# A change to a kernel

A Trainium2 kernel in raw Bass. Each change is traced through the code before it is run; then its result is given, and at the end why.

## The inputs

From the reference program:

~~~python
kernel_name = 'mk_macaron_d1_jaxref_r4_7e7b45'
_drawn_inputs = setup_inputs
def setup_inputs(seed: int=0):
    np.random.seed(seed)
    _w = jnp.asarray
    def _L0_attn_setup():
        import jax, jax.numpy as jnp
        import numpy as np
        DT = 0.01
        DAMP_MIN = 0.0005
        BATCH, SEQ, D_IN, N_STATE = (16, 512, 256, 128)
        key = jax.random.key(seed)
        k1, k2, k3, k4, k5 = jax.random.split(key, 5)
        u = jax.random.normal(k1, (BATCH, SEQ, D_IN), jnp.float32)
        A_real = jnp.minimum(jax.random.normal(k2, (N_STATE,), jnp.float32) * 0.1 - DAMP_MIN, -DAMP_MIN)
        A_imag = jax.random.normal(k3, (N_STATE,), jnp.float32)
        B = jax.random.normal(k4, (N_STATE, D_IN), jnp.float32) * 0.02
        C = jax.random.normal(k5, (D_IN, N_STATE), jnp.float32) * 0.02
        return {'u': u, 'A_real': A_real, 'A_imag': A_imag, 'B': B, 'C': C}
    _L0_attn_in = _L0_attn_setup()
    def _L0_ffn_setup():
        import jax, jax.numpy as jnp
        import numpy as np
        B, S, D, E, F = (2, 512, 256, 8, 1024)
        key = jax.random.key(seed)
        ks = jax.random.split(key, 4)
        return {'hidden_states': jax.random.normal(ks[0], (B, S, D), dtype=jnp.float32), 'Wr': jax.random.normal(ks[1], (D, E), dtype=jnp.float32) * (1.0 / np.sqrt(D)), 'W1': jax.random.normal(ks[2], (E, D, F), dtype=jnp.float32) * (1.0 / np.sqrt(D)), 'b1': jnp.zeros((E, F), dtype=jnp.float32), 'W2': jax.random.normal(ks[3], (E, F, D), dtype=jnp.float32) * (1.0 / np.sqrt(F)), 'b2': jnp.zeros((E, D), dtype=jnp.float32)}
    _L0_ffn_in = _L0_ffn_setup()
    _d = {'L0_attn_u': _L0_attn_in['u'], 'L0_attn_A_real': _L0_attn_in['A_real'], 'L0_attn_A_imag': _L0_attn_in['A_imag'], 'L0_attn_B': _L0_attn_in['B'], 'L0_attn_C': _L0_attn_in['C'], 'L0_ffn_Wr': _L0_ffn_in['Wr'], 'L0_ffn_W1': _L0_ffn_in['W1'], 'L0_ffn_b1': _L0_ffn_in['b1'], 'L0_ffn_W2': _L0_ffn_in['W2'], 'L0_ffn_b2': _L0_ffn_in['b2']}
    _x0 = _d['L0_attn_u']
    _d['L0_attn_u'] = jax.random.normal(jax.random.fold_in(jax.random.key(seed), 1), (1, 4096, 256), dtype=_x0.dtype)
    del _x0
    return _d
def setup_inputs(seed=0):
    import zlib
    import numpy as np
    out = dict(_drawn_inputs(seed))
    spreads = {'L0_ffn_b1': (0.0, 0.279), 'L0_ffn_b2': (0.0, 0.1)}
    factors = {}
    for name, (base, spread) in spreads.items():
        noise = np.random.default_rng([zlib.crc32(name.encode()), seed]).standard_normal(out[name].shape)
        drawn = base * np.exp(spread * noise) if base else spread * noise
        out[name] = jnp.asarray(drawn.astype(out[name].dtype))
    for name, factor in factors.items():
        out[name] = (out[name] * factor).astype(out[name].dtype)
    return out
~~~

## The kernel

This version passes the check below. Parts that the changes do not touch are left out, as marked.

~~~python
from contextlib import ExitStack
import concourse.bass as bass
from concourse import mybir
F32 = mybir.dt.float32
F16 = mybir.dt.float16
BF16 = mybir.dt.bfloat16
I32 = mybir.dt.int32
U32 = mybir.dt.uint32
U8 = mybir.dt.uint8
ALU = mybir.AluOpType
ACT = mybir.ActivationFunctionType
AX = mybir.AxisListType.X
ABSMAX = bass.bass_isa.ReduceOp.absmax
P = 128
T = 4096
D = 256
DC = D // P
E = 8
F = 1024
FC = F // P
N = 128
NJ = T // P
CH = 512
CT = CH // P
NC = T // CH
NT = NJ + E - 1
# ... lines 27 to 29 left out
DT = 0.01
BIG = 8192.0
SX = 2.0 ** 10
TOP = 2.0 ** 14
HB = float(D)
EXPONENT = 0x7F800000
# ... lines 36 to 41 stand in the diff
    engine.wait_ge(sem, value)
    if not isinstance(value, int):
        engine.sem_inc(held, 1)
def tile(turn, k):
    turn, k = turn + k // RING, k % RING
    return turn * RING + k, k, turn
def over_tiles(engine, step):
    for k in range(RING):
        step(0, k)
    with engine.Fori(1, TURNS) as it:
        for k in range(RING):
# ... lines 53 to 58 stand in the diff
    def __init__(self, engine, sem, held=None):
        self.engine, self.sem, self.held = engine, sem, held
        self.n = 0
        self.turns = 0
    def link(self, instruction):
# ... lines 64 to 77 stand in the diff
    x2_dram = nc.dram_tensor("x_after_ssm", [T, D], F32, kind="Internal").ap()
    ctx = ExitStack()
    with ctx:
        def sb(name, shape, dt=F32):
# ... lines 82 to 95 stand in the diff
        tid = sb("tid", [P, NJ])
        mhalf = sb("mhalf", [P, CT])
        wr = sb("wr", [P, DC, E])
        bt = sb("bt", [P, DC, N])
        ct = sb("ct", [P, D])
        b1t = sb("b1t", [P, E * FC])
        ev = sb("ev", [P, 24])
        turn = sb("turn", [P, 2, CH])
        back = sb("back", [P, 2, CH])
        rho = sb("rho", [P, 1])
        state = sb("state", [P, 2])
        wmax2 = sb("wmax2", [P, 2, 2])
        wall2 = sb("wall2", [P, 2, 2])
        b1max = sb("b1max", [P, E])
        b1all = sb("b1all", [P, E])
        wall = sb("wall", [P, 2 * E])
        wpow = sb("wpow", [P, 2 * E])
        wscale = sb("wscale", [P, 2 * E])
        hpow = sb("hpow", [P, E])
        hscale = sb("hscale", [P, E])
        inv1 = sb("inv1", [P, E])
        inv2 = sb("inv2", [P, E])
        logits = sb("logits", [P, NJ, E])
        nmean = sb("nmean", [P, NJ])
        rstd = sb("rstd", [P, NJ])
        halfp = sb("halfp", [P, NJ])
# ... lines 122 to 144 stand in the diff
        sval = view(8192, NJ, 4, NT)
        onerow = [view(13312 + k * GR * P, GR, P) for k in range(2)]
        rt = [view(14336 + 256 * k, E * NJ) for k in range(6)]
        hb = [view(k * 1024, FC, P) for k in range(2)]
# ... lines 149 to 154 left out
        xs = [view(k * CT * D, CT, D) for k in range(4)]
        uns = [view(4096 + k * CT * D, CT, D) for k in range(2)]
        uts = view(6144, DC, CH)
        xn3 = [view(7168 + k * CT * D, CT, D) for k in range(2)]
# ... lines 159 to 161 left out
        aa = view(12288, 2, CH)
        hr = [view(13312 + k * CH, CH) for k in range(2)]
        recf = sb("recf", [P, RING, 3])
        gidx = sb("gidx", [P, RING], I32)
        sidx = sb("sidx", [P, RING], I32)
# ... lines 167 to 174 stand in the diff
        wload = [sem(f"wload{k}") for k in range(4)]
# ... lines 176 to 179 left out
        dve_chain = sem("dve_chain")
        pool_chain = sem("pool_chain")
        pool_held, act_held, dve_held = sem("pool_held"), sem("act_held"), sem("dve_held")
# ... lines 183 to 194 stand in the diff
        w_hi = sem("w_hi")
        w_ws = sem("w_ws")
        w_lo = sem("w_lo")
        b1_max = sem("b1_max")
        b1_all = sem("b1_all")
        inv_done = sem("inv_done")
        S = {}
        for ph in (1, 2):
            S[ph] = {k: sem(f"{k}_{ph}") for k in (
                "diff exps onehot counts pos row rowused sorted_sb b2in rec sidx xn turned "
                "xt_hi xt m1 gelu h_hi hsplit m2 o_chain o").split()}
            S[ph]["gath"] = [sem(f"gath{k}_{ph}") for k in range(RING)]
# ... lines 207 to 209 left out
        s_stats, s_un, s_ut, s_uts, s_g, s_in, s_hr, s_y, s_x2, s_st3, s_xn3, s_t3, s_xt3, s_lg, s_lgsb = (
            sem(n) for n in ("s_stats s_un s_ut s_uts s_g s_in s_hr s_y s_x2 s_st3 s_xn3 s_t3 s_xt3 s_lg "
                             "s_lgsb").split())
        W1 = A["L0_ffn_W1"].rearrange("e (c p) f -> e p c f", p=P)
        W2 = A["L0_ffn_W2"].rearrange("e (c p) d -> e p c d", p=P)
        u_chunks = u.rearrange("(n i p) d -> n p i d", p=P, i=CT)
        x1_chunks = x1_dram.rearrange("(n i p) d -> n p i d", p=P, i=CT)
        x2_chunks = x2_dram.rearrange("(n i p) d -> n p i d", p=P, i=CT)
        ENTRY = NC // 2
        def in_slot(k):
            return len(range(k, NT, RING))
        def later(it):
            return not (isinstance(it, int) and it == 0)
# ... lines 223 to 235 stand in the diff
        araw = sb("araw", [P, 2])
        NPAR = 6
        block = ctx.enter_context(nc.Block())
        @block.sync
        def _(sp):
            sp.dma_start(araw[:, 0:1], A["L0_attn_A_real"].unsqueeze(1)).then_inc(par_in, 16)
            sp.dma_start(araw[:, 1:2], A["L0_attn_A_imag"].unsqueeze(1)).then_inc(par_in, 16)
            sp.dma_start(braw, A["L0_attn_B"]).then_inc(par_in, 16)
# ... lines 244 to 261 stand in the diff
                    sp.wait_ge(w_lo, 2 * E)
                sp.dma_start(b2b, A["L0_ffn_b2"].rearrange("e d -> (e d)").partition_broadcast(P)) \
                    .then_inc(S[ph]["b2in"], 16)
            load_b2(1)
            for k in range(RING):
                sp.wait_ge(S[1]["scat"][k], 16 * in_slot(k))
            for c in range(NC):
                if c >= 4:
                    sp.wait_ge(s_store[c % 4], 16 * (c // 4))
                    sp.wait_ge(s_xn3, c - 3)
                sp.dma_start(xs[c % 4], x1_chunks[c]).then_inc(sx[c % 4], 16)
                if c >= 3:
                    sp.wait_ge(s_x2, c - 2)
                    sp.dma_start(x2_chunks[c - 3], xs[(c - 3) % 4]).then_inc(s_store[(c - 3) % 4], 16)
            for c in range(NC - 3, NC):
                sp.wait_ge(s_x2, c + 1)
                sp.dma_start(x2_chunks[c], xs[c % 4]).then_inc(s_store[c % 4], 16)
            load_b2(2)
            for k in range(RING):
                sp.wait_ge(S[2]["scat"][k], 16 * in_slot(k))
        @block.gpsimd
        def _(pool):
            chain = Chain(pool, pool_chain, pool_held)
            pool.iota(iota_i[:], [[1, P]], base=0, channel_multiplier=0).then_inc(iota_done, 1)
# ... lines 286 to 316 stand in the diff
                hold(pool, pool_held, s["sorted_sb"], 1)
                if ph == 2:
                    for k in range(4):
                        hold(pool, pool_held, s_store[k], 16 * (NC // 4))
                else:
                    hold(pool, pool_held, w_lo, 2 * E)
                def fetch(turn, k):
# ... lines 324 to 326 left out
                    pool.tensor_copy(recf[:, k, :], sortf[:, at(q, 1), :].squeeze(1)).then_inc(s["rec"], 1)
# ... lines 328 to 346 left out
                def step(turn, k):
                    q = tile(turn, k)[0]
                    if has(q, AHEAD):
                        norm(turn, k - AHEAD)
                    if has(q, RING):
                        scatter(turn, k - RING)
                    fetch(turn, k)
# ... lines 354 to 356 left out
                    norm(TURNS, k)
# ... lines 358 to 392 stand in the diff
                act.activation(rt[1], rt[0], ACT.Exp).then_inc(s["exps"], 1)
                act.wait_ge(s["sorted_sb"], 1)
                act.wait_ge(inv_done, 1)
                def step(turn, k):
                    q, k, turn = tile(turn, k)
                    e = act.value_load(eid[0:1, at(q, 1)], min_val=0, max_val=E - 1)
                    for half in range(2):
                        act.wait_ge(s["m1"], q * 2 + half + 1)
                        if half == 0 and (not isinstance(q, int) or q >= 2):
                            act.wait_ge(s["hsplit"], q * 2 - 2)
                        for f in range(half * 4, half * 4 + 4):
                            src = bank[2 * (k % 2) + half][:, (f % 4) * P:(f % 4 + 1) * P]
                            last = act.activation(hb[k % 2][:, f, :], src, ACT.Gelu,
                                                  bias=b1t[:, bass.ds(e * FC + f, 1)], scale=inv1[:, bass.ds(e, 1)])
                        last.then_inc(s["gelu"], 1)
                over_tiles(act, step)
# ... lines 409 to 414 stand in the diff
                    for d in range(DC):
                        last = act.copy(uts[:, d, :], bank[d][:])
# ... lines 417 to 422 stand in the diff
                    for d in range(DC):
                        last = act.copy(xt3[:, d, :], bank[2 + d][:])
                    last.then_inc(s_xt3, 1)
            ffn(2)
        @block.vector
        def _(dve):
            chain = Chain(dve, dve_chain, dve_held)
            link = chain.link
            dve.wait_ge(iota_done, 2)
# ... lines 432 to 530 stand in the diff
                ej = lambda a: a.rearrange("p (e j) -> p e j", e=E)
# ... lines 532 to 534 left out
                first = rt[5][:, NJ:2 * NJ]
# ... lines 536 to 540 left out
                dve.tensor_tensor(je(rt[0]), logits[:], over_e(top), ALU.subtract).then_inc(s["diff"], 1)
                link(dve.tensor_tensor(je(rt[2]), logits[:], over_e(top), ALU.is_equal))
                link(dve.tensor_tensor(je(rt[2]), je(rt[2]), rev[:].unsqueeze(1).to_broadcast([P, NJ, E]), ALU.mult))
                link(dve.tensor_reduce(first, je(rt[2]), AX, ALU.max))
# ... lines 545 to 550 stand in the diff
                dve.tensor_scalar(halfp[:], halfp[:], 0.5, None, ALU.mult)
                dve.wait_ge(s["counts"], 1)
                link(dve.tensor_copy(rt[2], bank[5][:, 256:512]))
# ... lines 554 to 601 left out
            def ffn(ph):
# ... lines 603 to 631 left out
                def result(turn, k):
# ... lines 633 to 645 left out
                    dve.scalar_tensor_tensor(o, o, recf[:, k, 2:3], xg[k], ALU.mult, ALU.add).then_inc(s["o"], 1)
                def step(turn, k):
                    q = tile(turn, k)[0]
                    if not isinstance(q, int) or q + 2 < NT:
                        split_x(turn, k + 2)
                    if not isinstance(q, int) or q + 1 < NT:
                        split_h(turn, k + 1)
                    result(turn, k)
                split_x(0, 0)
                split_x(0, 1)
                split_h(0, 0)
# ... lines 657 to 668 stand in the diff
                    dve.wait_ge(s_g, b + 1)
# ... lines 670 to 687 left out
                    dve.tensor_tensor(hr[b % 2], aa[:, 0, :], aa[:, 1, :], ALU.subtract).then_inc(s_hr, 1)
                    dve.wait_ge(s_hr, b + 1)
                if 2 <= c <= NC + 1:
                    b = c - 2
                    dve.wait_ge(s_y, b + 1)
                    for h in range(2):
                        rows = xs[b % 4][:, 2 * h:2 * h + 2, :]
                        last = dve.tensor_tensor(rows, rows, bank[6 + h][:].rearrange("p (i d) -> p i d", d=D), ALU.add)
# ... lines 696 to 708 stand in the diff
            dve.wait_ge(s_lgsb, NC)
# ... lines 710 to 712 left out
        def _(pe):
            pe.wait_ge(const_done, 1)
            pe.wait_ge(par_in, 16 * NPAR)
# ... lines 716 to 718 left out
            pe.transpose(bank[5][:, 0:E * FC], b1raw, ident[0:E * FC, 0:E * FC]).then_inc(par_t, 1)
            def turn_rows(src, banks, done):
                for d in range(DC):
                    for i in range(CT):
                        last = pe.transpose(banks[d][:, i * P:(i + 1) * P], src[:, i, d * P:(d + 1) * P], ident[:])
                last.then_inc(done, 1)
            def route_logits(src, dst, done):
                for i in range(CT):
                    for d in range(DC):
# ... lines 728 to 749 stand in the diff
                    pe.wait_ge(s["row"], g + 1)
                    for i in range(GR):
                        j = GR * g + i
                        last = pe.matmul(bank[4][:, 0:4 * NT], onerow[g % 2][:, i, :],
                                         sval[:, j, :, :].rearrange("p a b -> p (a b)"),
                                         start=(j == 0), stop=(j == NJ - 1))
                    last.then_inc(s["rowused"], 1)
                pe.wait_ge(s["sorted_sb"], 1)
            def ffn(ph):
                s = S[ph]
                def turn_tile(turn, k):
# ... lines 761 to 764 left out
                    for d in range(DC):
                        last = pe.transpose(bank[6 + k % 2][:, d * P:(d + 1) * P], xng[k % 2][:, d * P:(d + 1) * P],
                                            ident[:])
# ... lines 768 to 774 stand in the diff
                    for half in range(2):
                        acc = bank[2 * (k % 2) + half]
# ... lines 777 to 783 stand in the diff
                            n = 0
                            for wpart in range(2):
                                for d in range(DC):
# ... lines 787 to 790 left out
                        last.then_inc(s["m1"], 1)
                def product2(turn, k, w):
                    q, k, turn = tile(turn, k)
                    acc = bank[4 + k % 2]
                    if has(q, 2):
                        pe.wait_ge(s["o"], q - 1)
# ... lines 797 to 803 stand in the diff
                        pe.matmul(acc[:], hs[k % 2][:, 0, f, :], rhs, start=(f == 0), stop=False)
                        last = pe.matmul(acc[:, 0:D], hs[k % 2][:, 1, f, :], rhs[:, 0:D], start=False, stop=(f == FC - 1))
                    last.then_inc(s["m2"], 1)
                def step(turn, k):
                    q = tile(turn, k)[0]
                    w = expert(q)
                    if not isinstance(q, int) or q + 1 < NT:
                        w_next = expert(q + 1)
                    if not isinstance(q, int) or q + 2 < NT:
                        turn_tile(turn, k + 2)
                    if not isinstance(q, int) or q + 1 < NT:
                        product1(turn, k + 1, w_next)
                    product2(turn, k, w)
# ... lines 817 to 867 left out
~~~

## The check

Each version is built for the chip and then run in the instruction-level simulator with its race detector on. The run must end, and the outputs must be finite and agree with the reference within bounds. A version can fail by a data race, a semaphore race, a deadlock, NaN or inf, wrong values, a read of memory that it has not written, or a refusal by the build. The simulator fills memory that was never written with NaN and refuses most reads of bytes that still belong to an earlier tile.

## Change 1, to the kernel above

~~~diff
--- before.py
+++ after.py
@@ -36,6 +36,7 @@
 TINY = 1e-30
 WE = DC * F
 WB = 2 * WE * 2
+LAG = 4
 TURNS = NT // RING
 AHEAD = 2
 def hold(engine, held, sem, value):
@@ -53,6 +54,11 @@
             step(it, k)
     for k in range(NT - TURNS * RING):
         step(TURNS, k)
+def chunk(turn, k):
+    turn, k = turn + k // 2, k % 2
+    return turn * 2 + k, k, turn
+def before(q, end):
+    return not isinstance(q, int) or q < end
 def has(q, n):
     return not isinstance(q, int) or q >= n
 class Chain:
@@ -64,14 +70,19 @@
         instruction.then_inc(self.sem, 1)
         self.n += 1
         hold(self.engine, self.held, self.sem, self.turns + self.n)
-    def loop(self, turns, body):
+    def over_chunks(self, step):
         start = self.n
-        body(0)
-        per = self.n - start
-        with self.engine.Fori(1, turns) as it:
-            self.turns, self.n = it * per, start
-            body(it)
-        self.turns, self.n = 0, start + per * turns
+        step(0, 0)
+        step(0, 1)
+        first = self.n - start
+        with self.engine.Fori(1, NC // 2 - 1) as it:
+            self.turns, self.n = it * first, start
+            step(it, 0)
+            step(it, 1)
+            assert self.n - start == first
+        self.turns, self.n = 0, start + first * (NC // 2 - 1)
+        step(NC // 2 - 1, 0)
+        step(NC // 2 - 1, 1)
 def macaron(nc, A):
     u, out = A["L0_attn_u"][0], A["out"][0]
     x1_dram = nc.dram_tensor("x_after_ffn1", [T, D], F32, kind="Internal").ap()
@@ -82,14 +93,14 @@
             return ctx.enter_context(nc.sbuf_tensor(name, shape, dt))
         def sem(name):
             return ctx.enter_context(nc.semaphore(name))
-        w1s = sb("w1s", [P, E * WB], U8)
-        w2s = sb("w2s", [P, E * WB], U8)
+        ARENA = 15872
+        big = sb("weights_arena", [P, 2 * E * WB + 4 * ARENA], U8)
         iota_r = sb("iota_r", [P, P])
         part = sb("part", [P, 1])
         part_i = sb("part_i", [P, 1], I32)
         iota_i = sb("iota_i", [P, P], I32)
         ident = sb("ident", [P, P])
-        before = sb("before", [P, P], BF16)
+        earlier = sb("earlier", [P, P], BF16)
         ones = sb("ones", [P, P], BF16)
         one = sb("one", [P, 1])
         rev = sb("rev", [P, E])
@@ -122,23 +133,18 @@
         sortf = sb("sortf", [P, NT, 3])
         sorti = sb("sorti", [P, NT, 2], I32)
         eid = sb("eid", [P, NT], I32)
-        ARENA = 15872
-        arena = sb("arena", [P, ARENA])
         def view(at, *shape, dt=F32):
             size = 1
             for s in shape:
                 size *= s
             words = size // 2 if dt is F16 else size
             assert at + words <= ARENA
-            a = arena[:, at:at + words]
-            if dt is not F32:
-                a = a.bitcast(dt)
+            a = big[:, 2 * E * WB + 4 * at:2 * E * WB + 4 * (at + words)].bitcast(dt)
             names = "abcd"[:len(shape)]
             if len(shape) == 1:
                 return a
             return a.rearrange("p (" + " ".join(names) + ") -> p " + " ".join(names),
                                **{n: s for n, s in zip(names, shape)})
-        stage = [view(k * WE, WE) for k in range(4)]
         xc = [view(8192 + k * CT * D, CT, D) for k in range(2)]
         xnc = [view(10240 + k * CT * D, CT, D) for k in range(2)]
         xtc = view(12288, DC, CH)
@@ -167,8 +173,9 @@
         stats = sb("stats", [P, 4, CT, 6])
         mv = sb("mv", [P, 4, CT, 2])
         ve = sb("ve", [P, 4, CT])
-        nm = sb("nm", [P, 4, CT])
-        rs = sb("rs", [P, 4, CT])
+        nm = sb("nm", [P, 2, CT])
+        rs = sb("rs", [P, 2, CT])
+        nb = sb("nb", [P, 4, CT])
         bank = [ctx.enter_context(nc.psum_tensor(f"bank{k}", [P, 512], F32)) for k in range(8)]
         par_in = sem("par_in")
         xload = [sem(f"xload{k}") for k in range(2)]
@@ -183,12 +190,14 @@
         rho_in = sem("rho_in")
         rho_out = sem("rho_out")
         a_stats = sem("a_stats")
+        a_nb = sem("a_nb")
+        s_nb = sem("s_nb")
+        s_nb3 = sem("s_nb3")
         a_xn = sem("a_xn")
         a_t = sem("a_t")
         a_xt = sem("a_xt")
         a_lg = sem("a_lg")
         a_lgsb = sem("a_lgsb")
-        a_rstd = sem("a_rstd")
         w_max = sem("w_max")
         w_all = sem("w_all")
         w_sc = sem("w_sc")
@@ -223,13 +232,15 @@
         def at(q, n):
             return bass.ds(q * n, n)
         def weight_parts(e, which):
+            a = big[:, bass.ds(e * (2 * WB) + which * WB, WB)].bitcast(F16)
             if which == 0:
-                a = w1s[:, bass.ds(e * WB, WB)].bitcast(F16).rearrange("p (h w) -> p h w", h=2)
+                a = a.rearrange("p (h w) -> p h w", h=2)
             else:
-                a = w2s[:, bass.ds(e * WB, WB)].bitcast(F16).rearrange("p (f h d) -> p h f d", f=FC, h=2)
+                a = a.rearrange("p (f h d) -> p h f d", f=FC, h=2)
             return a[:, 0], a[:, 1]
-        def staged(b):
-            return stage[b] if b % 2 == 0 else stage[b].rearrange("p (f d) -> p f d", f=FC)
+        def raw(e, which):
+            a = big[:, bass.ds(e * (2 * WB) + (which + LAG) * WB, WB)].bitcast(F32)
+            return a if which == 0 else a.rearrange("p (f d) -> p f d", f=FC)
         braw = view(14336, D)
         craw = view(14592, DC, N)
         b1raw = view(14848, P)[0:E * FC]
@@ -244,18 +255,27 @@
             sp.dma_start(craw, A["L0_attn_C"].rearrange("(c p) n -> p c n", p=P)).then_inc(par_in, 16)
             sp.dma_start(wr[:], A["L0_ffn_Wr"].rearrange("(c p) e -> p c e", p=P)).then_inc(par_in, 16)
             sp.dma_start(b1raw, A["L0_ffn_b1"].rearrange("e (c p) -> (e c) p", p=P)).then_inc(par_in, 16)
-            def entry(it):
-                for k in range(2):
-                    if later(it):
-                        sp.wait_ge(a_xn, 2 * it - 1 + k)
-                    sp.dma_start(xc[k], u_chunks[bass.ds(it * 2 + k, 1)].squeeze(0)).then_inc(xload[k], 16)
-                    for b in (2 * k, 2 * k + 1):
-                        if later(it):
-                            sp.wait_ge(w_lo, 4 * it - 3 + b)
-                        src = (W1 if b % 2 == 0 else W2)[bass.ds(it * 2 + k, 1)].squeeze(0)
-                        dst = stage[b].rearrange("p (c f) -> p c f", c=DC if b % 2 == 0 else FC)
-                        sp.dma_start(dst, src).then_inc(wload[b], 16)
-            Chain(sp, None).loop(ENTRY, entry)
+            def load_x(turn, k):
+                c, k, turn = chunk(turn, k)
+                if has(c, 2):
+                    sp.wait_ge(a_xn, c - 1)
+                sp.dma_start(xc[k], u_chunks[bass.ds(c, 1)].squeeze(0)).then_inc(xload[k], 16)
+            def load_weights(turn, k):
+                e, k, turn = chunk(turn, k)
+                for which, W in enumerate((W1, W2)):
+                    sp.dma_start(big[:, bass.ds(e * (2 * WB) + (which + LAG) * WB, WB)].bitcast(F32)
+                                 .rearrange("p (c f) -> p c f", c=W.shape[2]),
+                                 W[bass.ds(e, 1)].squeeze(0)).then_inc(wload[2 * k + which], 16)
+            def entry(turn, k):
+                c = chunk(turn, k)[0]
+                if before(c, NC - 1):
+                    load_weights(turn, k + 1)
+                if before(c, NC - 2):
+                    load_x(turn, k + 2)
+            load_x(0, 0)
+            load_weights(0, 0)
+            load_x(0, 1)
+            Chain(sp, None).over_chunks(entry)
             def load_b2(ph):
                 sp.wait_ge(S[ph]["sorted_sb"], 1)
                 if ph == 1:
@@ -286,31 +306,34 @@
             pool.iota(part_i[:], [[0, 1]], base=0, channel_multiplier=1).then_inc(iota_done, 1)
             pool.memset(mhalf[:], -0.5).then_inc(iota_done, 1)
             hold(pool, pool_held, iota_done, 3)
-            hold(pool, pool_held, rho_in, 1)
-            pool.tensor_tensor(ev[:, 13:14], ev[:, 12:13], mhalf[:, 0:1], ALU.pow).then_inc(rho_out, 1)
-            def normalise(k, src, dst, stats_ready, n, done):
-                hold(pool, pool_held, stats_ready, n)
-                chain.link(pool.tensor_tensor(rs[:, k, :], ve[:, k, :], mhalf[:], ALU.pow))
-                for i in range(CT):
-                    last = pool.tensor_scalar(dst[:, i, :], src[:, i, :], nm[:, k, i:i + 1], rs[:, k, i:i + 1],
-                                              ALU.add, ALU.mult)
-                last.then_inc(done, 1)
-            def entry(it):
-                for k in range(2):
-                    if later(it):
-                        hold(pool, pool_held, a_t, 2 * it - 1 + k)
-                        hold(pool, pool_held, a_rstd, 2 * it - 1 + k)
-                    normalise(k, xc[k], xnc[k], a_stats, it * 2 + k + 1, a_xn)
-                    hold(pool, pool_held, w_max, it * 4 + 2 * k + 2)
-                    pool.partition_all_reduce(wall2[:, k, :], wmax2[:, k, :], P, ABSMAX) \
-                        .then_inc(w_all, 1)
-                    for b in (2 * k, 2 * k + 1):
-                        hold(pool, pool_held, w_ws, it * 4 + b + 1)
-                        hi, lo = weight_parts(it * 2 + k, b % 2)
-                        pool.tensor_tensor(lo, staged(b), hi, ALU.subtract).then_inc(w_lo, 1)
-            chain.loop(ENTRY, entry)
+            def inv_std(slot, means, to, ready, n, done):
+                hold(pool, pool_held, ready, n)
+                chain.link(pool.tensor_tensor(to, ve[:, slot, :], mhalf[:], ALU.pow))
+                pool.tensor_tensor(nb[:, slot, :], means, to, ALU.mult).then_inc(done, 1)
+            def entry_std(turn, k):
+                c, k, turn = chunk(turn, k)
+                if has(c, 2):
+                    hold(pool, pool_held, a_xn, c - 1)
+                inv_std(k, nmean[:, at(c, CT)], rstd[:, at(c, CT)], a_stats, c + 1, a_nb)
+            def low_parts(turn, k):
+                e, k, turn = chunk(turn, k)
+                for which in range(2):
+                    hi, lo = weight_parts(e, which)
+                    hold(pool, pool_held, w_ws, 2 * e + which + 1)
+                    pool.tensor_tensor(lo, raw(e, which), hi, ALU.subtract).then_inc(w_lo, 1)
+            def entry(turn, k):
+                c = chunk(turn, k)[0]
+                if before(c, NC - 1):
+                    entry_std(turn, k + 1)
+                hold(pool, pool_held, w_max, 2 * c + 2)
+                pool.partition_all_reduce(wall2[:, k, :], wmax2[:, k, :], P, ABSMAX).then_inc(w_all, 1)
+                if has(c, 1):
+                    low_parts(turn, k - 1)
+            entry_std(0, 0)
+            chain.over_chunks(entry)
             hold(pool, pool_held, b1_max, 1)
             pool.partition_all_reduce(b1all[:], b1max[:], P, ABSMAX).then_inc(b1_all, 1)
+            low_parts(NC // 2 - 1, 1)
             def ffn(ph, src, dst):
                 s = S[ph]
                 table = src
@@ -358,35 +381,54 @@
                 for k in range(left - RING, left):
                     scatter(TURNS, k)
             ffn(1, u, x1_dram)
+            hold(pool, pool_held, rho_in, 1)
+            pool.tensor_tensor(ev[:, 13:14], ev[:, 12:13], mhalf[:, 0:1], ALU.pow).then_inc(rho_out, 1)
             for c in range(NC + 2):
                 if c < NC:
                     if c >= 2:
-                        hold(pool, pool_held, s_ut, c - 1)
-                    normalise(c % 2, xs[c % 4], uns[c % 2], s_stats, c + 1, s_un)
+                        hold(pool, pool_held, s_un, c - 1)
+                    inv_std(c % 2, nm[:, c % 2, :], rs[:, c % 2, :], s_stats, c + 1, s_nb)
                 if c >= 2:
                     d = c - 2
                     if d >= 2:
-                        hold(pool, pool_held, s_t3, d - 1)
-                    normalise(2 + d % 2, xs[d % 4], xn3[d % 2], s_st3, d + 1, s_xn3)
+                        hold(pool, pool_held, s_xn3, d - 1)
+                    inv_std(2 + d % 2, nmean[:, d * CT:(d + 1) * CT], rstd[:, d * CT:(d + 1) * CT], s_st3, d + 1, s_nb3)
             ffn(2, x2_dram, out)
         @block.scalar
         def _(act):
-            def entry(it):
-                for k in range(2):
-                    hold(act, act_held, a_t, it * 2 + k + 1)
-                    if later(it) or k:
-                        hold(act, act_held, a_lg, it * 2 + k)
-                    for d in range(DC):
-                        last = act.copy(xtc[:, d, :], bank[2 * k + d][:])
-                    last.then_inc(a_xt, 1)
-                    for b in (2 * k, 2 * k + 1):
-                        hold(act, act_held, w_sc, it * 2 + k + 1)
-                        hi, lo = weight_parts(it * 2 + k, b % 2)
-                        scale = wscale[:, bass.ds(it * 4 + b, 1)]
-                        act.activation(hi, staged(b), ACT.Copy, scale=scale).then_inc(w_hi, 1)
-                        hold(act, act_held, w_hi, it * 4 + b + 1)
-                        act.activation(stage[b], stage[b], ACT.Copy, scale=scale).then_inc(w_ws, 1)
-            Chain(act, None).loop(ENTRY, entry)
+            def normalise(slot, src, dst, scales, ready, n, done):
+                hold(act, act_held, ready, n)
+                for i in range(CT):
+                    last = act.activation(dst[:, i, :], src[:, i, :], ACT.Identity, bias=nb[:, slot, i:i + 1],
+                                          scale=scales(i))
+                last.then_inc(done, 1)
+            def entry_rows(turn, k):
+                c, k, turn = chunk(turn, k)
+                if has(c, 2):
+                    hold(act, act_held, a_t, c - 1)
+                normalise(k, xc[k], xnc[k], lambda i: rstd[:, bass.ds(c * CT + i, 1)], a_nb, c + 1, a_xn)
+            def entry(turn, k):
+                c = chunk(turn, k)[0]
+                if before(c, NC - 1):
+                    entry_rows(turn, k + 1)
+                hold(act, act_held, a_t, c + 1)
+                if has(c, 1):
+                    hold(act, act_held, a_lg, c)
+                for d in range(DC):
+                    last = act.copy(xtc[:, d, :], bank[2 * k + d][:])
+                last.then_inc(a_xt, 1)
+                hold(act, act_held, w_sc, c + 1)
+                for which in range(2):
+                    hi, lo = weight_parts(c, which)
+                    src = raw(c, which)
+                    scale = wscale[:, bass.ds(c * 2 + which, 1)]
+                    if has(c, 2):
+                        hold(act, act_held, w_lo, 2 * c + which - LAG + 1)
+                    act.activation(hi, src, ACT.Copy, scale=scale).then_inc(w_hi, 1)
+                    hold(act, act_held, w_hi, 2 * c + which + 1)
+                    act.activation(src, src, ACT.Copy, scale=scale).then_inc(w_ws, 1)
+            entry_rows(0, 0)
+            Chain(act, None).over_chunks(entry)
             def ffn(ph):
                 s = S[ph]
                 act.wait_ge(s["diff"], 1)
@@ -409,6 +451,9 @@
             ffn(1)
             for c in range(NC + 2):
                 if c < NC:
+                    if c >= 2:
+                        act.wait_ge(s_ut, c - 1)
+                    normalise(c % 2, xs[c % 4], uns[c % 2], lambda i: rs[:, c % 2, i:i + 1], s_nb, c + 1, s_un)
                     act.wait_ge(s_ut, c + 1)
                     if c >= 1:
                         act.wait_ge(s_g, c)
@@ -417,6 +462,10 @@
                     last.then_inc(s_uts, 1)
                 if c >= 2:
                     d3 = c - 2
+                    if d3 >= 2:
+                        act.wait_ge(s_t3, d3 - 1)
+                    normalise(2 + d3 % 2, xs[d3 % 4], xn3[d3 % 2], lambda i: rstd[:, d3 * CT + i:d3 * CT + i + 1],
+                              s_nb3, d3 + 1, s_xn3)
                     act.wait_ge(s_t3, d3 + 1)
                     if d3 >= 1:
                         act.wait_ge(s_lg, d3)
@@ -432,99 +481,71 @@
             dve.tensor_copy(iota_r[:], iota_i[:])
             link(dve.tensor_copy(part[:], part_i[:]))
             dve.tensor_scalar(ident[:], iota_r[:], part[:], None, ALU.is_equal).then_inc(const_done, 1)
-            dve.tensor_scalar(before[:], iota_r[:], part[:], None, ALU.is_gt)
+            dve.tensor_scalar(earlier[:], iota_r[:], part[:], None, ALU.is_gt)
             dve.memset(ones[:], 1.0)
             dve.memset(one[:], 1.0)
             dve.tensor_scalar(rev[:], iota_r[:, 0:E], -1.0, float(E), ALU.mult, ALU.add)
             link(dve.tensor_scalar(tid[:], iota_r[:, 0:NJ], float(P), -BIG, ALU.mult, ALU.add))
             dve.tensor_scalar(tid[:], tid[:], part[:], None, ALU.add)
-            col = lambda k: ev[:, k:k + 1]
-            dve.wait_ge(par_in, 16 * NPAR)
-            link(dve.tensor_scalar(ev[:, 0:2], araw[:], DT / 2, None, ALU.mult))
-            dve.tensor_scalar(col(2), col(0), -1.0, 1.0, ALU.mult, ALU.add)
-            dve.tensor_scalar(col(3), col(0), 1.0, None, ALU.add)
-            link(dve.tensor_tensor(col(4), col(1), col(1), ALU.mult))
-            dve.scalar_tensor_tensor(col(5), col(2), col(2), col(4), ALU.mult, ALU.add)
-            link(dve.scalar_tensor_tensor(col(6), col(3), col(2), col(4), ALU.mult, ALU.subtract))
-            dve.reciprocal(col(7), col(5))
-            link(dve.tensor_tensor(col(8), col(2), col(3), ALU.add))
-            link(dve.tensor_tensor(col(9), col(8), col(1), ALU.mult))
-            dve.tensor_tensor(col(10), col(6), col(7), ALU.mult)
-            link(dve.tensor_tensor(col(11), col(9), col(7), ALU.mult))
-            dve.tensor_scalar(col(14), col(2), col(7), DT ** 0.5, ALU.mult, ALU.mult)
-            dve.tensor_scalar(col(15), col(1), col(7), DT ** 0.5, ALU.mult, ALU.mult)
-            link(dve.tensor_tensor(col(16), col(10), col(10), ALU.mult))
-            dve.scalar_tensor_tensor(col(12), col(11), col(11), col(16), ALU.mult, ALU.add).then_inc(rho_in, 1)
-            dve.wait_ge(rho_in, 1)
-            dve.wait_ge(rho_out, 1)
-            dve.tensor_tensor(rho[:], col(12), col(13), ALU.mult)
-            dve.tensor_scalar(turn[:, 0, 0:1], col(10), col(13), None, ALU.mult)
-            link(dve.tensor_scalar(turn[:, 1, 0:1], col(11), col(13), None, ALU.mult))
-            n = 1
-            while n < CH:
-                c0, s0 = turn[:, 0, 0:n], turn[:, 1, 0:n]
-                cn, sn = turn[:, 0, n - 1:n], turn[:, 1, n - 1:n]
-                dve.tensor_scalar(back[:, 0, 0:n], s0, sn, None, ALU.mult)
-                link(dve.tensor_scalar(back[:, 1, 0:n], c0, sn, None, ALU.mult))
-                dve.scalar_tensor_tensor(turn[:, 0, n:2 * n], c0, cn, back[:, 0, 0:n], ALU.mult, ALU.subtract)
-                link(dve.scalar_tensor_tensor(turn[:, 1, n:2 * n], s0, cn, back[:, 1, 0:n], ALU.mult, ALU.add))
-                n *= 2
-            tmp = aa
-            dve.tensor_scalar(tmp[:, 0, :], turn[:, 1, :], col(15), None, ALU.mult)
-            link(dve.tensor_scalar(tmp[:, 1, :], turn[:, 0, :], col(15), None, ALU.mult))
-            dve.scalar_tensor_tensor(back[:, 0, :], turn[:, 0, :], col(14), tmp[:, 0, :], ALU.mult, ALU.subtract)
-            dve.scalar_tensor_tensor(back[:, 1, :], turn[:, 1, :], col(14), tmp[:, 1, :], ALU.mult, ALU.add)
-            link(dve.memset(state[:], 0.0))
             dve.wait_ge(par_t, 1)
             dve.tensor_copy(bt[:], bank[4][:, 0:DC * N].rearrange("p (c n) -> p c n", c=DC))
             dve.tensor_copy(ct[:], bank[4][:, DC * N:DC * N + D]).then_inc(par_sb, 1)
             link(dve.tensor_copy(b1t[:], bank[5][:, 0:E * FC]))
             dve.tensor_reduce(b1max[:], b1t[:].rearrange("p (e c) -> p e c", c=FC), AX, ALU.max,
                               apply_absolute_value=True).then_inc(b1_max, 1)
-            def row_stats(src, k, done):
+            def row_stats(src, k, means, done):
                 for i in range(CT):
                     last = dve.bn_stats(stats[:, k, i, :], src[:, i, :])
                 link(last)
                 for i in range(CT):
                     last = dve.bn_aggr(mv[:, k, i, :], stats[:, k, i, :])
                 link(last)
-                dve.tensor_scalar(nm[:, k, :], mv[:, k, :, 0], -1.0, None, ALU.mult)
+                dve.tensor_scalar(means, mv[:, k, :, 0], -1.0, None, ALU.mult)
                 dve.tensor_scalar(ve[:, k, :], mv[:, k, :, 1], EPS, None, ALU.add).then_inc(done, 1)
-            def entry(it):
-                for k in range(2):
-                    dve.wait_ge(xload[k], it * 16 + 16)
-                    if later(it):
-                        dve.wait_ge(a_xn, 2 * it - 1 + k)
-                    row_stats(xc[k], k, a_stats)
-                    for b in (2 * k, 2 * k + 1):
-                        dve.wait_ge(wload[b], it * 16 + 16)
-                        dve.tensor_reduce(wmax2[:, k, b % 2:b % 2 + 1], stage[b], AX, ALU.max,
-                                          apply_absolute_value=True).then_inc(w_max, 1)
-                    dve.wait_ge(a_xn, it * 2 + k + 1)
-                    dve.tensor_copy(nmean[:, at(it * 2 + k, CT)], nm[:, k, :])
-                    dve.tensor_copy(rstd[:, at(it * 2 + k, CT)], rs[:, k, :]).then_inc(a_rstd, 1)
-                    two = at(it * 2 + k, 2)
-                    dve.wait_ge(w_all, it * 2 + k + 1)
-                    link(dve.tensor_scalar(wall[:, two], wall2[:, k, :], TINY, None, ALU.max))
-                    link(dve.tensor_scalar(wpow[:, two].bitcast(I32), wall[:, two].bitcast(I32), EXPONENT, None,
-                                           ALU.bitwise_and))
-                    link(dve.reciprocal(wscale[:, two], wpow[:, two]))
-                    dve.tensor_scalar(wscale[:, two], wscale[:, two], TOP, None, ALU.mult).then_inc(w_sc, 1)
-                    dve.wait_ge(a_lg, it * 2 + k + 1)
-                    dve.tensor_copy(logits[:, at(it * 2 + k, CT), :],
-                                    bank[6][:, k * CT * E:(k + 1) * CT * E].rearrange("p (i e) -> p i e", e=E)) \
-                        .then_inc(a_lgsb, 1)
-            chain.loop(ENTRY, entry)
-            dve.wait_ge(b1_all, 1)
-            w2x = lambda t, k: t[:, 0:2 * E].rearrange("p (e k) -> p k e", k=2)[:, k, :]
-            link(dve.scalar_tensor_tensor(hpow[:], w2x(wall, 0), HB, b1all[:], ALU.mult, ALU.add))
-            link(dve.tensor_scalar(hpow[:].bitcast(I32), hpow[:].bitcast(I32), EXPONENT, None, ALU.bitwise_and))
-            link(dve.reciprocal(hscale[:], hpow[:]))
-            dve.tensor_scalar(hscale[:], hscale[:], TOP, None, ALU.mult)
-            dve.tensor_scalar(inv1[:], w2x(wpow, 0), 1.0 / (TOP * SX), None, ALU.mult)
-            link(dve.tensor_scalar(hpow[:], hpow[:], 1.0 / TOP, None, ALU.mult))
-            dve.scalar_tensor_tensor(inv2[:], w2x(wpow, 1), 1.0 / TOP, hpow[:], ALU.mult, ALU.mult) \
-                .then_inc(inv_done, 1)
+            def entry_stats(turn, k):
+                c, k, turn = chunk(turn, k)
+                dve.wait_ge(xload[k], turn * 16 + 16)
+                if has(c, 2):
+                    dve.wait_ge(a_nb, c - 1)
+                row_stats(xc[k], k, nmean[:, at(c, CT)], a_stats)
+            def entry_logits(turn, k):
+                c, k, turn = chunk(turn, k)
+                dve.wait_ge(a_lg, c + 1)
+                dve.tensor_copy(logits[:, at(c, CT), :],
+                                bank[6 + k][:, 0:CT * E].rearrange("p (i e) -> p i e", e=E)).then_inc(a_lgsb, 1)
+            def entry(turn, k):
+                c = chunk(turn, k)[0]
+                if before(c, NC - 1):
+                    entry_stats(turn, k + 1)
+                for which in range(2):
+                    dve.wait_ge(wload[2 * k + which], turn * 16 + 16)
+                    dve.tensor_reduce(wmax2[:, k, which:which + 1],
+                                      big[:, bass.ds(c * (2 * WB) + (which + LAG) * WB, WB)].bitcast(F32),
+                                      AX, ALU.max, apply_absolute_value=True).then_inc(w_max, 1)
+                if has(c, 1):
+                    entry_logits(turn, k - 1)
+                two = at(c, 2)
+                dve.wait_ge(w_all, c + 1)
+                link(dve.tensor_scalar(wall[:, two], wall2[:, k, :], TINY, None, ALU.max))
+                link(dve.tensor_scalar(wpow[:, two].bitcast(I32), wall[:, two].bitcast(I32), EXPONENT, None,
+                                       ALU.bitwise_and))
+                link(dve.reciprocal(wscale[:, two], wpow[:, two]))
+                dve.tensor_scalar(wscale[:, two], wscale[:, two], TOP, None, ALU.mult).then_inc(w_sc, 1)
+            entry_stats(0, 0)
+            chain.over_chunks(entry)
+            entry_logits(NC // 2 - 1, 1)
+            dve.wait_ge(a_lgsb, NC)
+            def product_scales():
+                dve.wait_ge(b1_all, 1)
+                w2x = lambda t, k: t[:, 0:2 * E].rearrange("p (e k) -> p k e", k=2)[:, k, :]
+                link(dve.scalar_tensor_tensor(hpow[:], w2x(wall, 0), HB, b1all[:], ALU.mult, ALU.add))
+                link(dve.tensor_scalar(hpow[:].bitcast(I32), hpow[:].bitcast(I32), EXPONENT, None, ALU.bitwise_and))
+                link(dve.reciprocal(hscale[:], hpow[:]))
+                dve.tensor_scalar(hscale[:], hscale[:], TOP, None, ALU.mult)
+                dve.tensor_scalar(inv1[:], w2x(wpow, 0), 1.0 / (TOP * SX), None, ALU.mult)
+                link(dve.tensor_scalar(hpow[:], hpow[:], 1.0 / TOP, None, ALU.mult))
+                dve.scalar_tensor_tensor(inv2[:], w2x(wpow, 1), 1.0 / TOP, hpow[:], ALU.mult, ALU.mult) \
+                    .then_inc(inv_done, 1)
             def route(ph):
                 s = S[ph]
                 je = lambda a: a.rearrange("p (j e) -> p j e", e=E)
@@ -545,6 +566,8 @@
                 onehot = rt[3][:, 0:E * NJ // 2].bitcast(BF16)
                 dve.tensor_tensor(swap(onehot), rev[:].unsqueeze(1).to_broadcast([P, NJ, E]), over_e(first),
                                   ALU.is_equal).then_inc(s["onehot"], 1)
+                if ph == 1:
+                    product_scales()
                 dve.wait_ge(s["exps"], 1)
                 link(dve.tensor_reduce(halfp[:], je(rt[1]), AX, ALU.add))
                 link(dve.reciprocal(halfp[:], halfp[:]))
@@ -657,12 +680,48 @@
                 over_tiles(dve, step)
             route(1)
             ffn(1)
+            col = lambda k: ev[:, k:k + 1]
+            link(dve.tensor_scalar(ev[:, 0:2], araw[:], DT / 2, None, ALU.mult))
+            dve.tensor_scalar(col(2), col(0), -1.0, 1.0, ALU.mult, ALU.add)
+            dve.tensor_scalar(col(3), col(0), 1.0, None, ALU.add)
+            link(dve.tensor_tensor(col(4), col(1), col(1), ALU.mult))
+            dve.scalar_tensor_tensor(col(5), col(2), col(2), col(4), ALU.mult, ALU.add)
+            link(dve.scalar_tensor_tensor(col(6), col(3), col(2), col(4), ALU.mult, ALU.subtract))
+            dve.reciprocal(col(7), col(5))
+            link(dve.tensor_tensor(col(8), col(2), col(3), ALU.add))
+            link(dve.tensor_tensor(col(9), col(8), col(1), ALU.mult))
+            dve.tensor_tensor(col(10), col(6), col(7), ALU.mult)
+            link(dve.tensor_tensor(col(11), col(9), col(7), ALU.mult))
+            dve.tensor_scalar(col(14), col(2), col(7), DT ** 0.5, ALU.mult, ALU.mult)
+            dve.tensor_scalar(col(15), col(1), col(7), DT ** 0.5, ALU.mult, ALU.mult)
+            link(dve.tensor_tensor(col(16), col(10), col(10), ALU.mult))
+            dve.scalar_tensor_tensor(col(12), col(11), col(11), col(16), ALU.mult, ALU.add).then_inc(rho_in, 1)
+            dve.wait_ge(rho_in, 1)
+            dve.wait_ge(rho_out, 1)
+            dve.tensor_tensor(rho[:], col(12), col(13), ALU.mult)
+            dve.tensor_scalar(turn[:, 0, 0:1], col(10), col(13), None, ALU.mult)
+            link(dve.tensor_scalar(turn[:, 1, 0:1], col(11), col(13), None, ALU.mult))
+            n = 1
+            while n < CH:
+                c0, s0 = turn[:, 0, 0:n], turn[:, 1, 0:n]
+                cn, sn = turn[:, 0, n - 1:n], turn[:, 1, n - 1:n]
+                dve.tensor_scalar(back[:, 0, 0:n], s0, sn, None, ALU.mult)
+                link(dve.tensor_scalar(back[:, 1, 0:n], c0, sn, None, ALU.mult))
+                dve.scalar_tensor_tensor(turn[:, 0, n:2 * n], c0, cn, back[:, 0, 0:n], ALU.mult, ALU.subtract)
+                link(dve.scalar_tensor_tensor(turn[:, 1, n:2 * n], s0, cn, back[:, 1, 0:n], ALU.mult, ALU.add))
+                n *= 2
+            tmp = aa
+            dve.tensor_scalar(tmp[:, 0, :], turn[:, 1, :], col(15), None, ALU.mult)
+            link(dve.tensor_scalar(tmp[:, 1, :], turn[:, 0, :], col(15), None, ALU.mult))
+            dve.scalar_tensor_tensor(back[:, 0, :], turn[:, 0, :], col(14), tmp[:, 0, :], ALU.mult, ALU.subtract)
+            dve.scalar_tensor_tensor(back[:, 1, :], turn[:, 1, :], col(14), tmp[:, 1, :], ALU.mult, ALU.add)
+            link(dve.memset(state[:], 0.0))
             for c in range(NC + 3):
                 if c < NC:
                     dve.wait_ge(sx[c % 4], 16 * (c // 4) + 16)
                     if c >= 2:
-                        dve.wait_ge(s_un, c - 1)
-                    row_stats(xs[c % 4], c % 2, s_stats)
+                        dve.wait_ge(s_nb, c - 1)
+                    row_stats(xs[c % 4], c % 2, nm[:, c % 2, :], s_stats)
                 if 1 <= c <= NC:
                     b = c - 1
                     g = bank[4]
@@ -696,13 +755,10 @@
                     last.then_inc(s_x2, 1)
                     dve.wait_ge(s_x2, b + 1)
                     if b >= 2:
-                        dve.wait_ge(s_xn3, b - 1)
-                    row_stats(xs[b % 4], 2 + b % 2, s_st3)
+                        dve.wait_ge(s_nb3, b - 1)
+                    row_stats(xs[b % 4], 2 + b % 2, nmean[:, b * CT:(b + 1) * CT], s_st3)
                 if c >= 3:
                     b = c - 3
-                    dve.wait_ge(s_xn3, b + 1)
-                    dve.tensor_copy(nmean[:, b * CT:(b + 1) * CT], nm[:, 2 + b % 2, :])
-                    dve.tensor_copy(rstd[:, b * CT:(b + 1) * CT], rs[:, 2 + b % 2, :])
                     dve.wait_ge(s_lg, b + 1)
                     dve.tensor_copy(logits[:, b * CT:(b + 1) * CT, :],
                                     bank[5][:, 0:CT * E].rearrange("p (i e) -> p i e", e=E)).then_inc(s_lgsb, 1)
@@ -728,22 +784,22 @@
                         last = pe.matmul(dst[:, i * E:(i + 1) * E], src[:, d, i * P:(i + 1) * P], wr[:, d, :],
                                          start=(d == 0), stop=(d == DC - 1))
                 last.then_inc(done, 1)
-            def entry(it):
-                for k in range(2):
-                    pe.wait_ge(a_xn, it * 2 + k + 1)
-                    if later(it):
-                        pe.wait_ge(a_xt, 2 * it - 1 + k)
-                    turn_rows(xnc[k], bank[2 * k:2 * k + 2], a_t)
-                    pe.wait_ge(a_xt, it * 2 + k + 1)
-                    if later(it) or k:
-                        pe.wait_ge(a_lgsb, it * 2 + k)
-                    route_logits(xtc, bank[6][:, k * CT * E:(k + 1) * CT * E], a_lg)
-            Chain(pe, None).loop(ENTRY, entry)
+            def entry(turn, k):
+                c = chunk(turn, k)[0]
+                pe.wait_ge(a_xn, c + 1)
+                if has(c, 2):
+                    pe.wait_ge(a_xt, c - 1)
+                turn_rows(xnc[k], bank[2 * k:2 * k + 2], a_t)
+                pe.wait_ge(a_xt, c + 1)
+                if has(c, 2):
+                    pe.wait_ge(a_lgsb, c - 1)
+                route_logits(xtc, bank[6 + k][:, 0:CT * E], a_lg)
+            Chain(pe, None).over_chunks(entry)
             def route(ph):
                 s = S[ph]
                 onehot = rt[3][:, 0:E * NJ // 2].bitcast(BF16)
                 pe.wait_ge(s["onehot"], 1)
-                pe.matmul(bank[5][:, 0:256], before[:], onehot, start=True, stop=True)
+                pe.matmul(bank[5][:, 0:256], earlier[:], onehot, start=True, stop=True)
                 pe.matmul(bank[5][:, 256:512], ones[:], onehot, start=True, stop=True).then_inc(s["counts"], 1)
                 pe.wait_ge(s["pos"], 1)
                 for g in range(NJ // GR):
@@ -768,7 +824,7 @@
                     last.then_inc(s["turned"], 1)
                 def expert(q):
                     e = pe.value_load(eid[0:1, at(q, 1)], min_val=0, max_val=E - 1)
-                    return pe.snap(e * WB)
+                    return pe.snap(e * (2 * WB))
                 def product1(turn, k, w):
                     q, k, turn = tile(turn, k)
                     pe.wait_ge(s["xt"], q + 1)
@@ -777,7 +833,7 @@
                         if has(q, 2):
                             pe.wait_ge(s["gelu"], q * 2 - 3 + half)
                         for f in range(4 * half, 4 * half + 4):
-                            weights = [w1s[:, bass.ds(w + 2 * (wpart * WE + d * F + f * P), 2 * P)].bitcast(F16)
+                            weights = [big[:, bass.ds(w + 2 * (wpart * WE + d * F + f * P), 2 * P)].bitcast(F16)
                                        for wpart in range(2) for d in range(DC)]
                             for block_of in weights:
                                 pe.lower_ap(block_of, for_matmul_weights=True)
@@ -797,7 +853,7 @@
                     for f in range(FC):
                         if f % 4 == 0:
                             pe.wait_ge(s["hsplit"], q * 2 + f // 4 + 1)
-                            both = [w2s[:, bass.ds(w + g * 4 * D, 4 * D)].bitcast(F16) for g in range(f, f + 4)]
+                            both = [big[:, bass.ds(w + (WB + g * 4 * D), 4 * D)].bitcast(F16) for g in range(f, f + 4)]
                             for block_of in both:
                                 pe.lower_ap(block_of)
                         rhs = both[f % 4]
~~~

### Trace

1. Hunks in order.
- `LAG = 4`, `chunk`, `before`; `over_chunks` replaces `Chain.loop`.
- `w1s`, `w2s` and `arena` become one byte tensor `big`; mask `before` becomes `earlier`; `view` is rebased; `stage` goes.
- `nm`, `rs` shrink to two slots; `nb` is added; semaphores `a_nb`, `s_nb`, `s_nb3` come in, `a_rstd` goes.
- `weight_parts` and `raw` address `big`, raw being four slots above its result.
- sync: `load_x`, `load_weights` on `wload[2 * k + which]`.
- gpsimd: `inv_std`, `low_parts`; the rho power moves after `ffn(1)`.
- scalar: `normalise` with Identity, for entry and both later normalisations; weight scaling waits on `w_lo`.
- vector: rho work moves after `ffn(1)`; entry is pipelined; `product_scales` moves into `route`.
- tensor: entry logits go to `bank[6 + k]`; weight addresses use `2 * WB`.

2. Space. WE = 2048 and WB = 8192 bytes. Before: 65536 + 65536 + 63488 = 194560 bytes. After: 131072 + 63488 = 194560. `nm` and `rs` lose 32 bytes each and `nb` takes 64. The total is unchanged.

3. Do raw weights collide with the arena? With i = 2e + which, raw occupies slot i + 4. For i = 15 this is slot 19, bytes 155648 to 163840, which is arena words 6144 to 8192. `xc` starts at word 8192, and `braw`, `craw`, `b1raw` start at 14336 or later. Closed: raw experts 6 and 7 take exactly the words of the old four stages.

4. Is a raw block overwritten too early? `act.activation(hi, src, ...)` for slot i covers raw(i-4). It waits `w_lo` at 2c + which - 3 = i - 3, so subtraction i - 4 is complete. For c=2, which=0 the value is 1. DVE's read of that raw block precedes `w_max`, `w_all` and `w_sc`, and the pool subtraction waits `w_ws`. The first four results sit in slots 0 to 3, where no raw lies. The data reuse closes, given that each DMA is known to have landed.

5. Chunk arithmetic and chain counts. `chunk(turn, -1)` gives turn-1, slot 1; `chunk(turn, 2)` gives turn+1, slot 0. NC = 8, so `Fori(1, 3)` covers c = 2..5 and the tail covers 6 and 7. The largest prefetch inside the loop is c+2 = 7. DVE links are two for statistics plus three for scales in each of steps 0 and 1, and the same in loop turns, so the assert holds. The prelude's links precede `start`. In the tail, step 7 has no next statistics, but nothing repeats after it.

6. The entry's wait cycle. ACT `entry(c)` first normalises c+1, needing `a_nb` c+2 and `a_t` c. Pool makes the former before its reduction; DVE makes the statistics before its weight reductions. PE `entry(c)` needs `a_xn` c+1, already given by the preceding ACT step, and `a_lgsb` c-1, given in DVE step c-1. At c=2, ACT wants `w_lo` 1: pool supplies it in step 1, after `w_max` 4, which DVE reaches without needing ACT's scaling of expert 2. No cycle is found.

7. Normalisation. `nmean` holds minus mean and `nb` holds nmean * rstd, so Identity forms rstd*x - mean*rstd. The Trainium skill's ScalarE page gives func(scale * in + bias) with [P,1] operands. For chunk 2, `nb[:, 0]` is rewritten after `a_xn` 1, and `ve[:, 0]` after `a_nb` 1. `xc[0]` is reloaded after `a_xn` 1, which follows both statistics and ACT's reads. Closed.

8. Weight loads. Does any wait separate two DMAs that increment one `wload`? `load_weights` itself has no wait. Sync's order is x0, w0, x1; entry 0: w1, then `sp.wait_ge(a_xn, 1)` and x2; entry 1: w2, then wait `a_xn` 2 and x3; entry 2: w3. Expert 0 has k=0 and expert 2 also has k=0, so W1[0] and W1[2] both add 16 to `wload[0]`, and W2[0] and W2[2] both add to `wload[1]`.

9. Could `a_xn` 1 imply that w0 landed? It comes from `entry_rows(0, 0)`, after `a_nb` 1, after `a_stats` 1 from `entry_stats(0, 0)`, after `xload[0]` 16. No `wload` wait lies on that path. Thus W1[2] may be issued while W1[0] is still in flight and DVE has not passed `dve.wait_ge(wload[0], 16)`.

10. Does the next pair behave the same? `a_xn` 2 comes from chunk 1, whose statistics DVE runs at the head of `entry(0, 0)`, still before `wload[0]`. Hence w3 can be issued before w1 lands, and `wload[2]`, `wload[3]` have the same overlap. Later the `a_xn` 3 wait follows DVE's entry 1, whose start follows the entry 0 weight waits, so some ordering returns for later experts. It does not repair experts 0/2 and 1/3.

11. Could one sync queue make the sum safe? The Trainium skill's DMA page says completion is not FIFO per issuing engine, and that two in-flight DMAs sharing a semaphore can satisfy the earlier wait with the later one's partial increments. On `wload[0]` alone, the first wait for 16 could be met by parts of W1[0] and W1[2]. If nothing else showed that W1[0] had landed, DVE would then reduce `raw(0, 0)` while its DMA may still be writing. The removed line `sp.wait_ge(w_lo, 4 * it - 3 + b)` was the order between those increments. This suspicion stands.

12. Parameters and moved work. DVE no longer waits `par_in`, but `par_t` comes from PE after `pe.wait_ge(par_in, 16 * NPAR)`, so `araw` has landed before its read. Pool reaches `rho_in` only after `ffn(1)`, and DVE produces it after its own `ffn(1)`. `product_scales` produces `inv_done`; ACT waits for it after issuing `exps`, while DVE needs only `b1_all`, which pool supplies after its entry. No cycle.

13. Second phase. At c=2, pool rewrites `nb` slot 0 after `s_un` 1 and DVE rewrites `ve` slot 0 after `s_nb` 1. For d=2, slot 2 waits `s_xn3` 1. Logits copied after `s_lg` also follow `s_xn3`, so `nmean` and `rstd` are ready. The PE lines of this phase are left out, so their position rests on the visible waits only.

14. Late entry data. `low_parts(3, 1)` reads raw expert 7 in arena words 4096 to 8192. Sync waits `w_lo` 16 before `b2b`, and pool holds 16 before fetching tiles; ACT's `hb` follows `m1`, which needs those fetched tiles. Closed. Entry logits alternate banks 6 and 7, with `a_lgsb` c-1 protecting reuse.

15. Weighing. The only standing suspicion is step 11: two DMAs with no `wload` wait between them add to `wload[0]`, and likewise on the other three. An SBUF hazard would follow from an ambiguous wait, so a semaphore race is forecast ahead of a data race. The remaining doubt is whether the detector accepts same-queue DMA increments as ordered.

Verdict before the run: it fails with a semaphore race (chance of passing: 15 in 100).

### Result

The version passed the check.

## Why change 1 passed

A near version failed with a data race:

~~~text
RaceCondition: Single-core race (core 0)
READ(logits) without proper synchronization with prior op WRITE(logits) which is DVE instruction #149, but this READ is only synchronized with DVE instructions through #147.
Prior Instruction I-4432 : DVE TensorCopy wait:S[a_lg]>=8 out=[dt.float32@logits_set+224:[[256, 128], [1, 32]]] in=[dt.float32@bank7_set:[[512, 128], [1, 32]]]  update:S[a_lgsb]++1
Current Instruction I-4433 : DVE TensorReduce out=[dt.float32@weights_arena_set+48384:[[48640, 128], [1, 32]]] in=[dt.float32@logits_set:[[256, 128], [8, 32], [1, 8]]] op=AluOpType.max axis=AxisListType.X  update:S[dve_chain]++1
~~~

From that version to this one:

~~~diff
--- before.py
+++ after.py
@@ -535,4 +535,5 @@
             chain.over_chunks(entry)
             entry_logits(NC // 2 - 1, 1)
+            dve.wait_ge(a_lgsb, NC)
             def product_scales():
                 dve.wait_ge(b1_all, 1)
~~~

The place where the near version breaks is the hand-over of the last logits. `entry_logits(NC // 2 - 1, 1)` copies chunk 7 from bank 7, and `route(1)` soon reduces all of `logits` on the same engine. `dve.wait_ge(a_lgsb, NC)` holds the vector engine until the eighth copy has completed.

The near version lacks only that line. Its message names both ends: I-4432 waits `a_lg` >= 8 and writes `logits`, while I-4433 reads all 32 tiles and is synchronized only through DVE #147, not #149.

The kernel before the change did not wait on `a_lgsb` there either. Its copy was followed by the product scales, whose `link(...)` calls wait for later DVE instructions. The change moved them into `product_scales()`, called in `route` after the logits have been read, so that cover was lost.

The rule comes from the message: a same-engine read needs synchronization with the earlier write. The Trainium skill's VectorE page agrees: the DRAIN that follows every DVE op by itself does not make a same-engine read-after-write safe.

The other risks close as the trace found: raw slots by the `w_lo` wait, reused `nb` and `ve` by `a_xn` and `a_nb`. The shared `wload` sums drew no report. That settles nothing about the chip.

The trace in hindsight. Step 11 raised a suspicion, and step 15 turned it into a forecast of the checker: it expected that two same-queue DMAs on one `wload` would be reported, though it named that as its remaining doubt. The run shows no report; why is not shown. The DMA page warns of two DMAs in flight on one semaphore, but here, for c < 7, DVE waits `xload` for chunk c+1, issued after the weights of expert c on the same queue, before it waits `wload` for expert c. The passing version still has two DMAs in flight on one `wload`; no chip run is shown.

Step 10 is also wrong that ordering returns for later experts. Weights e+2 are issued after `a_xn` e+1. Chunk e's statistics come at the head of DVE step e-1, before DVE waits for expert e's weights in step e. So experts 2 and 4 can overlap too, and so on to 5 and 7.

Step 12 followed the moved `product_scales` only for a deadlock. No step asked what its removal uncovered between `entry_logits(NC // 2 - 1, 1)` and the reduction in `route(1)`. The added `dve.wait_ge(a_lgsb, NC)` is printed and was never quoted.

To carry over. When a block with chained waits is moved away from between a DVE write and a DVE read, check that another wait covers the last write. For DMAs sharing a semaphore, look also at the waits that come before the shared one, and keep a chip hazard apart from what the checker will report.
